# A change to a kernel

A Trainium2 kernel in raw Bass. Each change is traced through the code before it is run; then its result is given, and at the end why.

## The inputs

The reference program's inputs, by name, type and shape:

~~~text
x: float32 [1250, 512]
src: int32 [40000]
dst: int32 [40000]
L0_gnn_Wk: float32 [512, 256]
L0_gnn_bk: float32 [256]
L0_gnn_Wq: float32 [512, 256]
L0_gnn_bq: float32 [256]
L0_gnn_Wv: float32 [512, 256]
L0_gnn_bv: float32 [256]
L0_gnn_Wa: float32 [256, 512]
L0_gnn_ba: float32 [512]
L0_gnn_Wf: float32 [512, 512]
L0_gnn_bf: float32 [512]
L0_mix_Wq: float32 [512, 512]
L0_mix_bq: float32 [512]
L0_mix_Wk: float32 [512, 512]
L0_mix_bk: float32 [512]
L0_mix_Wv: float32 [512, 512]
L0_mix_bv: float32 [512]
L0_mix_Wo: float32 [512, 512]
L0_mix_bo: float32 [512]
L0_ffn_ln1_g: float32 [512]
L0_ffn_ln1_b: float32 [512]
L0_ffn_Wr: float32 [512, 64]
L0_ffn_codebook: float32 [64, 64]
L0_ffn_W1: float32 [64, 512, 256]
L0_ffn_b1: float32 [64, 256]
L0_ffn_W2: float32 [64, 256, 512]
L0_ffn_b2: float32 [64, 512]
L0_ffn_Ws1: float32 [512, 1024]
L0_ffn_bs1: float32 [1024]
L0_ffn_Ws2: float32 [1024, 512]
L0_ffn_bs2: float32 [512]
L0_ffn_ffln_g: float32 [512]
L0_ffn_ffln_b: float32 [512]
L0_ffn_Wf1: float32 [512, 256]
L0_ffn_bf1: float32 [256]
L0_ffn_Wf2: float32 [256, 512]
L0_ffn_bf2: float32 [512]
~~~

## The kernel

This version passes the check below. Parts that the changes do not touch are left out, as marked.

~~~python
from contextlib import ExitStack
import numpy as np
import concourse.bass as bass
from concourse import mybir
F32 = mybir.dt.float32
F32R = mybir.dt.float32r
BF16 = mybir.dt.bfloat16
F16 = mybir.dt.float16
I32 = mybir.dt.int32
U32 = mybir.dt.uint32
ALU = mybir.AluOpType
ACT = mybir.ActivationFunctionType
AX = mybir.AxisListType
N, D, P = 1250, 512, 125
T = N // P
KD = D // 128
# ... lines 17 to 44 left out
ROWS = {"mbk": 0, "mbv": 1, "mbo": 2, "gbf": 3, "bs2": 4, "bf2": 5, "gbv": 6}
class Turns:
# ... lines 47 to 55 left out
    def bank(self, name, i):
        g = self.place[name][i]
        ring, base, first = self.of[g]
        return base + (g - first) % ring
# ... lines 60 to 63 left out
    def filled(self, name, i):
        return self.place[name][i] + 1
    def read(self, g):
        return self.who[g], self.who[:g + 1].count(self.who[g])
    def group_read(self, name, i):
        return self.read(self.place[name][i])
TURNS = Turns((6, 0, [
    ("xnT", ["act", "dve"] * 2), ("mix_q", ["act"] * 2), ("xnT", ["act", "dve"]), ("mix_q", ["act"]),
    ("xnT", ["act", "dve"]), ("mix_q", ["act"]), ("xnT", ["act", "dve"]), ("mix_q", ["act"] * 8),
]), (4, 0, [
    ("mix_kv", ["dve"] * 20),
# ... lines 75 to 112 left out
def steps_before():
    after = {"mix_q": [0] * 4 + [1, 2] * 4, "mix_kv": [1, 2, 1, 2, 2, 1, 2, 1, 2, 2] * 2,
             "mix_wo": [2, 1, 2, 1, 2, 1, 2, 1, 2, 2], "gnn_qk": [1] * 12, "gnn_v": [1, 1, 1, 0, 1, 1, 1, 0, 1, 1]}
    table, n = {}, 0
    for name in ("mix_q", "mix_kv", "mix_wo", "gnn_qk", "gnn_v"):
# ... lines 118 to 123 left out
def parts_beside():
# ... lines 125 to 133 left out
    for part in parts:
        table[min(PAIRS0 - 1, done * PAIRS0 // total)].append(part)
        done += cost[part[0]]
# ... lines 137 to 141 left out
def block_kernel(nc, A, out):
    ctx = ExitStack()
    with ctx:
# ... lines 145 to 148 left out
        def sem(name):
            return ctx.enter_context(nc.semaphore(name))
# ... lines 151 to 188 left out
        def ph(name, shape, dt, kb):
            return at(name, shape, dt, G + kb * KB)
        xs = ph("xs", [P, T, D], F32, 0)
        xn = ph("xn", [P, T, D], F32, 20)
        xnT = ph("xnT", [128, KD, N], F32, 40)
        gW = ph("gW", [128, 3, KD, HEADS * DK], F32, 60)
        mW = ph("mW", [128, 3, KD, D], F32, 72)
        mWo = ph("mWo", [128, KD, D], F32, 72)
        V = ph("V", [P, T, HEADS // 2, 3, DK], F32, 80)
        qT = ph("qT", [128, KD, N], F32, 0)
        eq = ph("eq", [128, 2, 500], F32, 96)
# ... lines 200 to 207 stand in the diff
        moT = ph("moT", [128, KD, N], F32, 0)
        fqk = ph("fqk", [128, 2, N], F32, 20)
        qk_hi = ph("qk_hi", [128, 2, N], F32R, 0)
        qk_lo = ph("qk_lo", [128, 2, N], F32R, 10)
        e_i = ph("e_i", [P, 2, EC], I32, 96)
        e_h = ph("e_h", [P, 2, EC], I32, 98.5)
        e_f = ph("e_f", [P, 2, EC], F32, 101)
        ends = ph("ends", [P, 2, GE], F32, 104.25)
        key = ph("key", [P, EC], F32, 104.875)
        low = ph("low", [P, EC], F16, 106.125)
        iotaW = ph("iotaW", [P, WN], F16, 106.75)
# ... lines 219 to 271 left out
        ones = ph("ones", [P, P], BF16, 126.75)
# ... lines 273 to 294 left out
        ps = ctx.enter_context(nc.psum_tensor("ps", [128, 8 * 512], F32))
        def bank(b, n, p=128, off=0):
            return ps[0:p, b * 512 + off:b * 512 + off + n]
# ... lines 298 to 300 left out
        def scores_of(n, w):
            o = (n % 3) * 1024
            return ps[0:P, o:o + 1024].rearrange("p (j n) -> p j n", j=2)[:, :, 0:w]
# ... lines 304 to 313 left out
        st_in = [sem(f"st_in{i}") for i in range(4)]
        w1_in = [sem(f"w1_in{u}") for u in range(4)]
        w2_in = [sem(f"w2_in{u}") for u in range(4)]
        consts = sem("consts")
        filled = sem("filled")
        act_read, dve_read = sem("act_read"), sem("dve_read")
        ln_var, ln_std = sem("ln_var"), sem("ln_std")
        y_var, y_std, f_var, f_std = sem("y_var"), sem("y_std"), sem("f_var"), sem("f_std")
        xy_kept, bf2_added = sem("xy_kept"), sem("bf2_added")
        xn_made, xr_set, xr_made = sem("xn_made"), sem("xr_set"), sem("xr_made")
        rs_made = sem("rs_made")
        feat_q = sem("feat_q")
# ... lines 326 to 332 stand in the diff
        cx_zero = sem("cx_zero")
        oh_made, c_sum, c_read = sem("oh_made"), sem("c_sum"), sem("c_read")
        levels_made, cx_made = sem("levels_made"), sem("cx_made")
        s_made, s_exp, att_made, att_used = sem("s_made"), sem("s_exp"), sem("att_made"), sem("att_used")
        head_kept = sem("head_kept")
        st_used = sem("st_used")
        wr_scaled, hT_scaled, hT_scaled2 = sem("wr_scaled"), sem("hT_scaled"), sem("hT_scaled2")
        z_made, z_out = sem("z_made"), sem("z_out")
        gap_made, gap_exp, m_made = sem("gap_made"), sem("gap_exp"), sem("m_made")
        comb_made, slots_made = sem("comb_made"), sem("slots_made")
        blocks_made, base_kept, passed_made, owner_made = sem("blocks_made"), sem("base_kept"), sem("passed_made"), sem("owner_made")
        gat_made = sem("gat_made")
# ... lines 345 to 357 left out
        def row(name, n=D):
            return rows[0:P, ROWS[name], 0:n]
        PARTS = [(0, 112), (112, P)]
        @blk.sync
        def _(sp):
            x_v = A["x"].rearrange("(t p) d -> p t d", p=P)
            for i in range(5):
                if i == 3:
                    sp.dma_start(mW[:, 0], A["mWqT"].rearrange("(p k) n -> p k n", k=KD)).then_inc(mwq_in, 16)
                for a, b in PARTS:
                    sp.dma_start(xs[a:b, 2 * i:2 * i + 2, :], x_v[a:b, 2 * i:2 * i + 2, :]).then_inc(x_in[i], 16)
            for name, j in ROWS.items():
                sp.dma_start(rows[:, j, :], A["rows"][j:j + 1, :].partition_broadcast(128)).then_inc(rows_in, 16)
            for j, w in enumerate(("mWkT", "mWvT")):
                sp.dma_start(mW[:, 1 + j], A[w].rearrange("(p k) n -> p k n", k=KD)).then_inc(mwkv_in, 16)
            for j, w in enumerate(("gWq", "gWk", "gWv")):
                sp.dma_start(gW[:, j], A[w].rearrange("(p k) n -> p k n", k=KD)).then_inc(gw_in, 16)
# ... lines 375 to 381 stand in the diff
                sp.wait_ge(qk_out[i], 32)
            for h in range(HEADS):
                if h == 4:
                    sp.wait_ge(filled, TURNS.filled("cT", 29))
                    sp.dma_start(Wa_s[:, :, :], A["Wa"].rearrange("(k p) n -> p k n", p=128)).then_inc(waf_in, 16)
                if h >= 4:
                    sp.wait_ge(st_used, h // 2 - 1)
                for j in range(4):
                    d = h * DK
                    sp.dma_start(Kst[32 * j:32 * j + 32, h % 4, :].bitcast(F32), qk_d[1, j // 2, d:d + DK, :]).then_inc(st_in[h % 4], 16)
                    sp.dma_start(Qst[32 * j:32 * j + 32, h % 4, 0:N].bitcast(F32), qk_d[0, j % 2, d:d + DK, :]).then_inc(st_in[h % 4], 16)
# ... lines 393 to 396 left out
            sp.wait_ge(filled, TURNS.filled("gnn_f", 9))
# ... lines 398 to 401 left out
            sp.wait_ge(act_read, TURNS.group_read("hT", 7)[1])
            sp.wait_ge(dve_read, TURNS.group_read("hT", 9)[1])
# ... lines 404 to 438 left out
            for t in range(T):
                sp.wait_ge(dve_read, TURNS.group_read("f2", t)[1])
# ... lines 441 to 445 left out
        def _(gp):
# ... lines 447 to 449 left out
            gp.drain()
            nc.gpsimd.affine_select(out=ident[:, :], in_=ident[:, :], compare_op=ALU.not_equal, fill=1.0,
                                    base=0, pattern=[[-1, 128]], channel_multiplier=1)
            gp.drain().then_inc(consts, 1)
            nc.gpsimd.iota(iotaW[:, :], pattern=[[1, NB], [NB, W]], base=0, channel_multiplier=0,
                           allow_small_or_imprecise_dtypes=True)
            nc.gpsimd.iota(iotaL[:, :, :], pattern=[[1, 128], [0, EG]], base=0, channel_multiplier=0,
                           allow_small_or_imprecise_dtypes=True)
            nc.gpsimd.memset(Cx[:, CX_DVE:, :], 0.0)
            gp.drain().then_inc(cx_zero, 1)
            for t in range(T):
                gp.wait_ge(rs_made, t // 2 + 1)
                nc.gpsimd.tensor_scalar(XR[:, t, :], xs[:, t, :], r1[:, t:t + 1], nb[:, t:t + 1], ALU.mult, ALU.add).then_inc(xr_set, 1)
            gp.wait_ge(ends_local, 1)
            nc.gpsimd.partition_all_reduce(ends[:, :, :].rearrange("p a g -> p (a g)"), gm[:, :, :].rearrange("p a g -> p (a g)"),
                                           P, bass.bass_isa.ReduceOp.max)
# ... lines 466 to 473 stand in the diff
            for t in range(T):
                nc.gpsimd.tensor_tensor(XR[:, t, :], XR[:, t, :], row("mbo"), ALU.add).then_inc(xr_made, 1)
            for i in range(4):
                gp.wait_ge(split_made, i + 1)
                w, m = i // 2, i % 2
                gp.dma_start(qk_d[w, 0, 128 * m:128 * m + 128, :], qk_hi[:, i % 2, :].bitcast(F32)).then_inc(qk_out[i], 16)
                gp.dma_start(qk_d[w, 1, 128 * m:128 * m + 128, :], qk_lo[:, i % 2, :].bitcast(F32)).then_inc(qk_out[i], 16)
            z_v = z_d.rearrange("(t p) d -> t p d", p=P)
            for t in range(T):
                gp.wait_ge(z_made, t + 1)
                gp.dma_start(z_v[t], yz[:, t, :]).then_inc(z_out, 16)
            nc.gpsimd.iota(iotaE_i[:, :], pattern=[[1, E]], base=0, channel_multiplier=0)
            gp.wait_ge(z_out, 16 * T)
            gp.wait_ge(act_read, TURNS.group_read("hT", 7)[1])
            gp.wait_ge(dve_read, TURNS.group_read("hT", 9)[1])
# ... lines 489 to 496 left out
            nc.gpsimd.memset(ones[:, :], 1.0)
            nc.gpsimd.memset(triS[:, :], 1.0)
            nc.gpsimd.memset(Zg[:, :, :], 0.0)
            gp.drain()
            nc.gpsimd.tensor_copy(iotaE[:, :], iotaE_i[:, :])
            nc.gpsimd.affine_select(out=ltri[:, :], in_=ones[:, :], compare_op=ALU.is_gt, fill=0.0,
# ... lines 503 to 505 left out
            nc.gpsimd.affine_select(out=triI[:, :], in_=ones[0:E, 0:E], compare_op=ALU.is_ge, fill=0.0,
                                    base=0, pattern=[[1, E]], channel_multiplier=-1)
            gp.drain().then_inc(consts, 1)
            gp.drain().then_inc(idxg_made, PAIRS0 - 2)
            gp.drain().then_inc(idxs_made, PAIRS0 - 2)
            gp.wait_ge(filled, TURNS.filled("rT", 2))
            for k in range(KD):
                nc.gpsimd.tensor_scalar(hT[:, k, 500:], hT[:, k, 500:], col("g1", k), col("b1ln", k), ALU.mult, ALU.add).then_inc(hT_scaled2, 1)
            def wait_alone(s, value, j):
                gp.wait_ge(s, value)
                nc.gpsimd.tensor_tensor(carry[:, j, :], eps[0:1, :], eps[0:1, :], ALU.add)
            def gather(u, idx):
                gp.indirect_dma_start(out=Zg[:, u, :], out_offset=None, in_=z_d,
                                      in_offset=bass.IndirectOffsetOnAxis(ap=idx, axis=0),
                                      bounds_check=N - 1, oob_is_err=False).then_inc(zg_in[u], 16)
            def scatter(u, idx):
                gp.indirect_dma_start(out=y_d, out_offset=bass.IndirectOffsetOnAxis(ap=idx, axis=0),
                                      in_=eo[:, u, :], in_offset=None,
                                      bounds_check=N * TOPK - 1, oob_is_err=False).then_inc(y_out[u], 16)
            gp.wait_ge(gat_made, 1)
            gather(0, gat[:, 0:1])
            gather(1, gat[:, 1:2])
            for p in range(PAIRS0):
                gp.wait_ge(tr_done, p + 1)
                gather(p % 2, gat[:, p + 2:p + 3])
                if p:
                    gp.wait_ge(e_read, p)
                    scatter((p - 1) % 2, lst[:, p - 1:p])
                if 2 <= p < 2 + T:
                    t = p - 2
                    gp.wait_ge(xy_kept, T)
                    nc.gpsimd.tensor_tensor(XR[:, t, :], XR[:, t, :], row("bf2"), ALU.add).then_inc(bf2_added, 1)
            H = gp.value_load(last[0:1, 0:1], min_val=PAIRS0 // 2 - 1, max_val=NP // 2 - 1)
            with gp.If(H > PAIRS0 // 2 - 1):
                with gp.Fori(PAIRS0 // 2 - 1, H) as h:
# ... lines 541 to 554 left out
            for t in range(T):
                gp.wait_ge(yt_used, t + 1)
                nc.gpsimd.tensor_tensor(XR[:, t, :], XR[:, t, :], HM[:, t, :], ALU.add).then_inc(xs_made, 1)
            for u in range(2):
                wait_alone(zg_in[u], 16 * H + 32, 0)
                gp.drain()
        @blk.vector
        def _(v):
            V_ = nc.vector
            def reads(name, i):
                v.wait_ge(filled, TURNS.filled(name, i))
            def stats(src, mvt, tiles, made):
                for t in tiles:
                    V_.bn_stats(st[:, t, :], src[:, t, :])
# ... lines 569 to 576 left out
            def normalise(dst, src, mvt, t):
                return V_.tensor_scalar(dst, src, mvt[:, t, 0:1], rs[:, t:t + 1], ALU.subtract, ALU.mult)
# ... lines 579 to 582 left out
            def x_scales(i):
                v.wait_ge(ln_std, i + 1)
                p = slice(2 * i, 2 * i + 2)
                V_.reciprocal(rs[:, p], rs[:, p])
                v.drain()
                V_.scalar_tensor_tensor(nb[:, p].unsqueeze(2), mv[:, p, 0:1], -1.0, rs[:, p].unsqueeze(2), ALU.mult, ALU.mult)
                V_.tensor_scalar(r1[:, p], rs[:, p], 1.0, None, ALU.add)
                v.drain().then_inc(rs_made, 1)
            def xnT_read(t):
                reads("xnT", t)
                V_.tensor_copy(xnT[:, :, t * P:t * P + P],
                               bank(TURNS.bank("xnT", t), 4 * P).rearrange("p (k n) -> p k n", k=4)).then_inc(dve_read, 1)
            def feature(i):
# ... lines 596 to 598 left out
                V_.scalar_tensor_tensor(qT[:, m, o:o + n], eq[:, i % 2, 0:n], 1.0, rq[:, i % 2, 0:n],
                                        ALU.min, ALU.add).then_inc(qT_made, 1)
# ... lines 601 to 623 left out
            V_.scalar_tensor_tensor(key[:, :], e_f[:, 1, :], float(NB), e_f[:, 0, :], ALU.mult, ALU.add)
# ... lines 625 to 631 left out
            V_.scalar_tensor_tensor(key[:, :].rearrange("p (g j) -> p g j", j=EG), ends[:, 1, :].unsqueeze(2).to_broadcast([P, GE, EG]),
                                    float(NB), key[:, :].rearrange("p (g j) -> p g j", j=EG), ALU.mult, ALU.add)
            V_.tensor_scalar(place_f[:, :], ends[0:1, 1, :], -1.0, None, ALU.mult)
            V_.tensor_tensor(gm[0:1, 0, :], ends[0:1, 0, :], ends[0:1, 1, :], ALU.add)
# ... lines 636 to 639 left out
            V_.tensor_scalar(gm[0:1, 1, 1:2], gm[0:1, 1, 0:1], 3277.0, 65536.0, ALU.mult, ALU.add)
# ... lines 641 to 645 left out
            def one_hots(s, k):
                V_.tensor_tensor(ohA[:, s, :, :], iotaL[:, :, :], low[:, bass.ds(k, EG)].unsqueeze(1).to_broadcast([P, 128, EG]), ALU.is_equal)
# ... lines 648 to 650 left out
            def add_counts(b, o):
                V_.tensor_tensor(Cx[:, :, bass.ds(o, W)], Cx[:, :, bass.ds(o, W)],
                                 bank(b, WN).rearrange("p (q r) -> p q r", q=NB), ALU.add).then_inc(c_read, 1)
# ... lines 654 to 660 left out
            def counted_before(name, i, part=slice(None)):
                for g in STEPS[name, i][part]:
# ... lines 663 to 673 left out
            xnT_read(9)
            feature(3)
            v.wait_ge(cx_zero, 1)
            for i in range(4, 12):
                counted_before("mix_q", i)
                feature(i)
            v.wait_ge(rows_in, 16 * len(ROWS))
            v.wait_ge(consts, 2)
            v.wait_ge(qT_made, 12)
            for t in range(T):
                counted_before("mix_kv", 2 * t, slice(0, 1))
# ... lines 685 to 708 stand in the diff
            for t in range(T):
                pairs = []
                for i in range(2):
                    reads("mix_o", 2 * t + i)
                    pairs.append(bank(TURNS.bank("mix_o", 2 * t + i), 260, P).rearrange("p (k n) -> p k n", k=2))
                    V_.tensor_scalar(zt[:, t % 2, 4 * i:4 * i + 4].rearrange("p (k h) -> p k h", k=2), pairs[i][:, :, 128:130],
                                     1e-6, None, ALU.add)
                v.drain()
                V_.reciprocal(zt[:, t % 2, :], zt[:, t % 2, :])
                v.drain()
                for i in range(2):
                    V_.tensor_tensor(mo[:, t, 256 * i:256 * i + 256].rearrange("p (k h d) -> p k h d", k=2, h=2),
                                     pairs[i][:, :, 0:128].rearrange("p k (h d) -> p k h d", h=2),
                                     zt[:, t % 2, 4 * i:4 * i + 4].rearrange("p (k h) -> p k h", k=2).unsqueeze(3).to_broadcast([P, 2, 2, 64]),
                                     ALU.mult).then_inc(dve_read, 1)
            for t in range(T):
# ... lines 725 to 727 left out
                V_.tensor_tensor(XR[:, t, :], bank(TURNS.bank("mix_wo", t), D, P), XR[:, t, :], ALU.add).then_inc(dve_read, 1)
            for i in range(4):
                for c in range(3):
                    counted_before("gnn_qk", 3 * i + c)
                    v.wait_ge(act_read, TURNS.group_read("gnn_qk", 3 * i + c)[1])
# ... lines 733 to 736 left out
                V_.tensor_tensor(qk_lo[:, i % 2, :], fqk[:, i % 2, :], qk_hi[:, i % 2, :].bitcast(F32), ALU.subtract)
# ... lines 738 to 742 left out
            for t in range(T):
                reads("gnn_v", t)
                V_.tensor_tensor(V[:, t, :, 0:3:2, :], bank(TURNS.bank("gnn_v", t), HEADS * DK, P).rearrange("p (h j d) -> p h j d", j=2, d=DK),
                                 row("gbv", HEADS * DK).rearrange("p (h j d) -> p h j d", j=2, d=DK), ALU.add).then_inc(dve_read, 1)
# ... lines 747 to 752 left out
            with v.If(L > 1):
                with v.Fori(1, L) as l:
                    v.drain()
                    V_.tensor_scalar(key[:, :], key[:, :], -float(WN), None, ALU.add)
                    V_.tensor_scalar(place_f[:, :], place_f[:, :], float(W), float(N), ALU.add, ALU.min)
# ... lines 758 to 767 left out
            for u in range(1, 30, 2):
                t, part = divmod(u, 3)
                n = 128 * (4, 4, 2)[part]
                reads("cT", u)
                V_.tensor_copy(C[:, t, 512 * part:512 * part + n], bank(TURNS.bank("cT", u), n, P)).then_inc(dve_read, 1)
            v.drain()
            v.wait_ge(act_read, TURNS.group_read("cT", 28)[1])
            V_.memset(ps[:, 6 * 512:].rearrange("p (b n) -> p b n", b=2)[:, :, THIRDS[2][1]:WIDE], 1.0)
            v.drain()
            def keep_heads(i, step):
                pair, (o, w) = i // 3, THIRDS[i % 3]
                w32 = w + -w % 32
                if step < 2:
                    if step == 0:
                        v.wait_ge(att_used, T * i + T)
                    c = slice(224 * step, (224, w32)[step])
                    V_.transpose(sumsT[:, c], sums_of(i, 0, 128, w32)[:, c])
                elif step == 2:
                    v.drain()
                    V_.tensor_scalar(dens[:, 0:w32 // 32], sumsT[:, 0:w32:32], TINY, None, ALU.add)
                    v.drain()
                    V_.reciprocal(dens[:, 0:w32 // 32], dens[:, 0:w32 // 32])
                elif step < 5:
                    if step == 3:
                        v.drain()
                    c = slice(7 * (step - 3), (7, w32 // 32)[step - 3])
                    V_.transpose(rden[:, 32 * c.start:32 * c.stop].rearrange("p (b q) -> p b q", q=32),
                                 dens[:, c].unsqueeze(2).to_broadcast([128, c.stop - c.start, 32]))
                else:
# ... lines 797 to 800 left out
                    c = slice(208 * half, (208, w)[half])
# ... lines 802 to 805 left out
            for n in range(SETS * T):
# ... lines 807 to 810 left out
                V_.tensor_tensor(att[:, n % 3, :, 0:w], scores_of(n, w), C[:, s, o:o + w].unsqueeze(1).to_broadcast([P, 2, w]), ALU.mult).then_inc(att_made, 1)
# ... lines 812 to 815 left out
            def spread(src, mvt, t, made):
                V_.bn_stats(st[:, t, :], src)
# ... lines 818 to 820 left out
            def norm_tile(dst, src, mvt, t, std):
# ... lines 822 to 824 left out
                return normalise(dst, src, mvt, t)
            for t in range(T + 1):
                if t < T:
                    reads("gnn_f", t)
                    V_.tensor_tensor(tf[:, t % 2, :], bank(TURNS.bank("gnn_f", t), D, P), row("gbf"), ALU.add).then_inc(dve_read, 1)
                    v.drain()
                    V_.scalar_tensor_tensor(XR[:, t, :], tf[:, t % 2, :], 0.0, XR[:, t, :], ALU.max, ALU.add)
                    v.drain()
                    spread(XR[:, t, :], mv, t, y_var)
                if t:
# ... lines 835 to 838 left out
                    V_.tensor_scalar(r1[:, t - 1:t], rr[:, t - 1, 0:1], 1.0, None, ALU.add)
                    V_.tensor_scalar(yz[:, t - 1, :], XR[:, t - 1, :], mv[:, t - 1, 0:1], rr[:, t - 1, 1:2],
                                     ALU.subtract, ALU.mult).then_inc(z_made, 1)
            for t in (8, 9):
                reads("hT", t)
                V_.tensor_copy(hT[:, :, t * P:t * P + P], bank(TURNS.bank("hT", t), KD * P).rearrange("p (k n) -> p k n", k=KD)).then_inc(dve_read, 1)
            V_.tensor_scalar(row("bs2"), row("bs2"), 0.25, None, ALU.mult)
            for i in range(2):
                reads("logit", i)
                V_.tensor_scalar(prob[:, 5 * i:5 * i + 5, :], bank(TURNS.bank("logit", i), 5 * E, P).rearrange("p (t e) -> p t e", t=5),
                                 1 / 0.7, None, ALU.mult).then_inc(dve_read, 1)
# ... lines 850 to 853 left out
            V_.tensor_tensor(sm[:, 2, :].unsqueeze(2), top8[:, :, 1:2], top8[:, :, 0:1], ALU.subtract).then_inc(gap_made, 1)
# ... lines 855 to 859 left out
            v.wait_ge(consts, 3)
            for k, M in ((0, M1), (1, M2)):
                V_.tensor_tensor(M[:, :, :], iotaE[:, :].unsqueeze(1).to_broadcast([P, T, E]),
                                 sm[:, 3 + k, :].unsqueeze(2).to_broadcast([P, T, E]), ALU.is_equal)
            v.drain()
            V_.tensor_tensor(Mb[:, :, :], M1[:, :, :], M2[:, :, :], ALU.add)
            v.drain().then_inc(m_made, 1)
            v.wait_ge(gap_exp, 1)
            V_.tensor_scalar(sm[:, 2, :], sm[:, 1, :], 1.0, None, ALU.add)
# ... lines 869 to 871 left out
            V_.reciprocal(wtop[:, :, 0:1], sm[:, 2, :].unsqueeze(2))
            V_.tensor_copy(idh[:, :, :], idw[:, :, :])
            v.drain()
            V_.tensor_tensor(wtop[:, :, 1:2], wtop[:, :, 0:1], sm[:, 1, :].unsqueeze(2), ALU.mult)
# ... lines 876 to 879 left out
            V_.tensor_tensor(prob[:, :, :], prob[:, :, :], tmpr[:, :, :], ALU.add)
# ... lines 881 to 884 left out
            V_.tensor_scalar(blkI[:, :], bank(TURNS.bank("rank", 0), P, E), float(R - 1), None, ALU.add).then_inc(dve_read, 1)
# ... lines 886 to 890 left out
            for i in range(2):
                reads("rank", 1 + i)
                V_.tensor_copy(rankS[:, 5 * i:5 * i + 5, :], bank(TURNS.bank("rank", 1 + i), 5 * E, P).rearrange("p (t e) -> p t e", t=5)).then_inc(dve_read, 1)
# ... lines 894 to 896 left out
            V_.tensor_copy(ends_s[:, :], bank(b, 1, E, E + 1)).then_inc(dve_read, 1)
            v.drain()
            V_.tensor_scalar(passed[:, :], iotaB[:, :], ends_s[:, 0:1], None, ALU.is_ge)
            V_.tensor_tensor(starts_s[:, :], ends_s[:, :], nblk[:, 0:1], ALU.subtract)
            v.drain()
            V_.scalar_tensor_tensor(mine[:, :], iotaB[:, :], starts_s[:, 0:1], passed[:, :], ALU.is_ge, ALU.subtract)
            V_.tensor_tensor(rankS[:, :, :], rankS[:, :, :], base_s[:, 0:E].unsqueeze(1).to_broadcast([P, T, E]), ALU.add)
            v.drain().then_inc(passed_made, 1)
            for k, M in ((0, M1), (1, M2)):
                V_.tensor_tensor(tmpr[:, :, :], M[:, :, :], rankS[:, :, :], ALU.mult)
                v.drain()
                V_.tensor_reduce(posf[:, k, :], tmpr[:, :, :], axis=AX.X, op=ALU.add)
                v.drain()
                if k == 0:
# ... lines 911 to 913 left out
                    V_.tensor_copy(b1T[:, :, :], bank(b, 2 * NB_MAX, 128, NB_MAX).rearrange("p (m n) -> p m n", m=2)).then_inc(dve_read, 1)
                    V_.tensor_scalar(last_i[:, :], base_s[0:1, E:E + 1], 1.0 / R, -1.0, ALU.mult, ALU.add)
# ... lines 916 to 925 left out
            V_.tensor_tensor(slots[:, :, 0, :], iotaQ[:, :].unsqueeze(1).to_broadcast([P, TOPK * T, NP]),
                             posh[:, 1, :].unsqueeze(2).to_broadcast([P, TOPK * T, NP]), ALU.is_equal)
            V_.tensor_tensor(rowhot[:, :, :], iotaR[:, :].unsqueeze(1).to_broadcast([P, TOPK * T, 128]),
                             posh[:, 0, :].unsqueeze(2).to_broadcast([P, TOPK * T, 128]), ALU.is_equal)
            v.drain()
            for j in range(2):
                V_.tensor_tensor(slots[:, :, 1 + j, :], slots[:, :, 0, :], idh[:, j, :].unsqueeze(2).to_broadcast([P, TOPK * T, NP]), ALU.mult)
            v.drain().then_inc(slots_made, 1)
            def shared_sum(t):
                reads("shared", t)
                V_.scalar_tensor_tensor(HM[:, t, :], bank(TURNS.bank("shared", t), D, P), 0.25, row("bs2"), ALU.mult, ALU.add).then_inc(dve_read, 1)
            def rows_turned(p, u):
                v.wait_ge(tr_done, p + 1)
                at_least(v, h_done, p - 1)
                for k in range(KD):
                    i = V_.tensor_scalar(hgT[:, u, k, :], bank(u, 128, 128, k * 128), col("g1", k), col("b1ln", k), ALU.mult, ALU.add)
# ... lines 942 to 948 left out
            V_.tensor_scalar(lf[:, :], bank(b, NP), -float(NOBODY), float(NOBODY), ALU.mult, ALU.add)
            v.drain()
            V_.tensor_tensor(lf[:, :], lf[:, :], bank(b, NP, 128, NP), ALU.add)
            v.drain()
            V_.tensor_tensor(lst[:, 0:NP], lf[:, :], bank(b, NP, 128, 2 * NP), ALU.add).then_inc(dve_read, 1)
# ... lines 954 to 957 left out
            V_.tensor_tensor(bf1F[:, :], bank(TURNS.bank("fb", 0), 2), col("bf1", 0, 2), ALU.add).then_inc(dve_read, 1)
# ... lines 959 to 962 left out
            for p in range(PAIRS0):
                rows_turned(p + 1, (p + 1) % 2)
                hidden_kept(p, p % 2)
                for name, t, part in BESIDE[p]:
                    if name == "shared" and part == 2:
# ... lines 968 to 974 left out
            def output(t):
# ... lines 976 to 979 left out
                V_.tensor_tensor(outS[:, t % 4, :], bank(TURNS.bank("f2", t), D, P), XR[:, t, :], ALU.add).then_inc(dve_read, 1)
            def weighed(tiles, k):
                for t in tiles:
                    if k == 0:
                        v.wait_ge(yt_in[t % YB], 16 * len(PARTS) * (t // YB + 1))
                    i = V_.scalar_tensor_tensor(HM[:, t, :], Yt[:, t % YB, k, :], wtop[:, t, k:k + 1], HM[:, t, :], ALU.mult, ALU.add)
# ... lines 986 to 988 left out
            def scales(g):
                p = slice(NORMS[g][0], NORMS[g][-1] + 1)
# ... lines 991 to 1015 left out
        def _(a):
            S_ = nc.scalar
            def reads(name, i):
                a.wait_ge(filled, TURNS.filled(name, i))
            for j, w in enumerate(("src", "dst")):
# ... lines 1021 to 1023 left out
            def x_std(i):
                a.wait_ge(ln_var, i + 1)
                S_.activation(rs[:, 2 * i:2 * i + 2].unsqueeze(2), mv[:, 2 * i:2 * i + 2, 1:2], ACT.Sqrt, bias=eps[:, :]).then_inc(ln_std, 1)
# ... lines 1027 to 1033 left out
            def features(i):
                c, m = divmod(i, KD)
                n = CHUNKS[c][1]
                reads("mix_q", i)
                if i >= 2:
                    a.wait_ge(qT_made, i - 1)
                b = bank(TURNS.bank("mix_q", i), n)
# ... lines 1041 to 1043 left out
            a.wait_ge(consts, 1)
# ... lines 1045 to 1056 left out
            a.wait_ge(ends_local, 1)
            features(0)
            features(1)
            xnT_read(4)
            x_norm(4)
            features(2)
            xnT_read(6)
            xnT_read(8)
            for i in range(3, 12):
                features(i)
            a.wait_ge(qT_made, 12)
            for t in range(T):
# ... lines 1069 to 1075 stand in the diff
                reads("moT", t)
                S_.copy(moT[:, :, t * P:t * P + P], bank(TURNS.bank("moT", t), 4 * P).rearrange("p (k n) -> p k n", k=4)).then_inc(act_read, 1)
            for i in range(4):
                for c, (o, n) in enumerate(CHUNKS):
                    reads("gnn_qk", 3 * i + c)
                    if i >= 2 and c == 0:
                        a.wait_ge(split_made, i - 1)
                    S_.activation(fqk[:, i % 2, o:o + n], bank(TURNS.bank("gnn_qk", 3 * i + c), n), ACT.Identity,
                                  bias=col("gbq" if i < 2 else "gbk", i % 2)).then_inc(act_read, 1)
            for u in range(0, 30, 2):
                t, part = divmod(u, 3)
                n = 128 * (4, 4, 2)[part]
                reads("cT", u)
                S_.copy(C[:, t, 512 * part:512 * part + n], bank(TURNS.bank("cT", u), n, P)).then_inc(act_read, 1)
# ... lines 1090 to 1137 left out
            def shared_hidden(i):
                c, g = divmod(i, 4)
                if c >= 2 and g == 0:
                    a.wait_ge(filled, TURNS.filled("shared", 2 * c - 3))
# ... lines 1142 to 1167 left out
            for p in range(PAIRS0):
# ... lines 1169 to 1171 left out
                for name, i, part in BESIDE[p]:
                    if name == "hidden" and part == 1:
# ... lines 1174 to 1192 left out
            def stds(g):
                p = slice(NORMS[g][0], NORMS[g][-1] + 1)
                a.wait_ge(f_var, g + 1)
                S_.activation(rs[:, p], mv[:, p, 1], ACT.Sqrt, bias=eps[:, :]).then_inc(f_std, 1)
            def normed(g):
                a.wait_ge(rz_made, g + 1)
                for t in NORMS[g]:
                    if t >= 4:
                        a.wait_ge(filled, TURNS.filled("fT", t - 4))
# ... lines 1202 to 1219 left out
        def _(pe):
            MM = nc.tensor.matmul
            def turn(name, i):
                g = TURNS.before(name, i)
                if g is not None:
                    who, count = TURNS.read(g)
                    pe.wait_ge(act_read if who == "act" else dve_read, count)
                return TURNS.bank(name, i)
            def read_by_now(name, i):
                who, count = TURNS.group_read(name, i)
                pe.wait_ge(act_read if who == "act" else dve_read, count)
            def x_transposed(tiles):
                for t in tiles:
# ... lines 1233 to 1236 left out
                    i.then_inc(filled, 1)
            pe.wait_ge(consts, 1)
            x_transposed(range(4))
            read_by_now("xnT", 2)
            read_by_now("xnT", 3)
            pe.wait_ge(mwq_in, 16)
            def counts(s, b):
                for j in range(EG):
                    i = MM(bank(b, WN), ohA[:, s, :, j], ohB[:, s, j, :], start=j == 0, stop=j == EG - 1)
# ... lines 1246 to 1252 left out
            for c, (o, n) in enumerate(CHUNKS):
                if c:
                    read_by_now("xnT", (0, 6, 8)[c])
                    read_by_now("xnT", (0, 7, 9)[c])
                for m in range(KD):
                    b = turn("mix_q", KD * c + m)
                    for k in range(KD):
                        i = MM(bank(b, n), mW[:, 0, k, m * 128:m * 128 + 128], xnT[:, k, o:o + n], start=k == 0, stop=k == KD - 1)
                    i.then_inc(filled, 1)
                    count_after("mix_q", KD * c + m)
                    if c == 0 and m:
# ... lines 1264 to 1274 stand in the diff
                    if t < 2:
                        read_by_now("mix_q", 8 + 2 * t + w)
                    b = turn("mix_kv", 2 * t + w)
                    for k in range(KD):
                        i = MM(bank(b, D, P), xnT[:, k, t * P:t * P + P], mW[:, 1 + w, k, :], start=k == 0, stop=k == KD - 1)
                    i.then_inc(filled, 1)
                    count_after("mix_kv", 2 * t + w)
# ... lines 1282 to 1288 stand in the diff
            for k in range(KD):
                i = MM(bank(b, 1, E), Wr_s[:, k, :], col("b1ln", k), start=k == 0, stop=k == KD - 1)
            i.then_inc(filled, 1)
            pe.wait_ge(kvb_made, 1)
            pe.wait_ge(qT_made, 12)
            for t in range(T):
                for i in range(2):
                    b = turn("mix_o", 2 * t + i)
                    for j in range(2):
                        k = MM(bank(b, 130, P, 130 * j), qT[:, 2 * i + j, t * P:t * P + P], kvb[:, 2 * i + j, :], start=True, stop=True)
                    k.then_inc(filled, 1)
            for t in range(T):
                read_by_now("mix_o", 2 * t + 1)
# ... lines 1302 to 1304 left out
                i.then_inc(filled, 1)
            pe.wait_ge(mwo_in, 16)
            for t in range(T):
                read_by_now("moT", t)
                b = turn("mix_wo", t)
                for k in range(KD):
                    i = MM(bank(b, D, P), moT[:, k, t * P:t * P + P], mWo[:, k, :], start=k == 0, stop=k == KD - 1)
                i.then_inc(filled, 1)
                count_after("mix_wo", t)
            pe.wait_ge(gw_in, 48)
            for i in range(4):
                for c, (o, n) in enumerate(CHUNKS):
                    b = turn("gnn_qk", 3 * i + c)
                    for k in range(KD):
                        j = MM(bank(b, n), gW[:, i // 2, k, (i % 2) * 128:(i % 2) * 128 + 128], xnT[:, k, o:o + n], start=k == 0, stop=k == KD - 1)
                    j.then_inc(filled, 1)
                    count_after("gnn_qk", 3 * i + c)
            for t in range(T):
                b = turn("gnn_v", t)
                for k in range(KD):
                    i = MM(bank(b, HEADS * DK, P), xnT[:, k, t * P:t * P + P], gW[:, 2, k, :], start=k == 0, stop=k == KD - 1)
                i.then_inc(filled, 1)
# ... lines 1327 to 1336 left out
            for u in range(30):
                t, part = divmod(u, 3)
                b = turn("cT", u)
                for j in range((4, 4, 2)[part]):
                    i = nc.tensor.transpose(bank(b, 128, P, 128 * j), Cx[:, 4 * part + j, P * t:P * t + P], ident[:, :])
                i.then_inc(filled, 1)
            for u in range(26, 30):
                read_by_now("cT", u)
            def scores(n):
# ... lines 1346 to 1348 left out
                for j in range(2):
# ... lines 1350 to 1352 left out
                    k = MM(scores_of(n, w)[:, j, :], Kst[:, h % 4, s * P:s * P + P], Qst[:, h % 4, o:o + w], start=True, stop=True)
# ... lines 1354 to 1356 left out
            def sums(n):
# ... lines 1358 to 1361 left out
                for j in range(2):
                    k = MM(sums_of(i, 64 * j, 64, w), V[:, s, pair, j:j + 2, :], att[:, n % 3, j, 0:w],
                           start=s == 0, stop=s == T - 1, skip_group_check=True)
# ... lines 1365 to 1373 left out
            def z_transposed(tiles):
                for t in tiles:
# ... lines 1376 to 1379 left out
                    i.then_inc(filled, 1)
            pe.wait_ge(head_kept, SETS - 1)
            pe.wait_ge(waf_in, 32)
            for c, (o, n) in enumerate(CHUNKS):
                if c == 1:
                    pe.wait_ge(head_kept, SETS)
                for m in range(KD):
                    b = turn("gnn_a", KD * c + m)
                    for k in range(2):
                        i = MM(bank(b, n), Wa_s[:, k, m:D:KD], aggT[:, k, o:o + n], start=k == 0, stop=k == 1)
                    i.then_inc(filled, 1)
                if c == 2:
                    z_transposed(range(6))
                for t in range(o // P, (o + n) // P):
                    b = turn("gnn_f", t)
                    for k in range(KD):
                        if t == o // P:
                            read_by_now("gnn_a", KD * c + k)
                        i = MM(bank(b, D, P), h1T[:, k, t * P:t * P + P], Wf_s[:, k, :], start=k == 0, stop=k == KD - 1)
                    i.then_inc(filled, 1)
            pe.wait_ge(wr_scaled, 1)
            def router(c, t):
                o, n = CHUNKS[c]
                read_by_now("hT", t)
                b = turn("rT", c)
                for k in range(KD):
                    i = MM(bank(b, n, E), Wr_s[:, k, :], hT[:, k, o:o + n], start=k == 0, stop=k == KD - 1)
                i.then_inc(filled, 1)
# ... lines 1408 to 1411 left out
            read_by_now("rT", 2)
            for c in range(2):
                b = turn("logit", c)
                for t in range(5):
                    i = MM(bank(b, E, P, t * E), rTs[:, (5 * c + t) * P:(5 * c + t + 1) * P], cbT_s[:, :], start=True, stop=True)
                i.then_inc(filled, 1)
            pe.wait_ge(ws1_in, 16)
            pe.wait_ge(hT_scaled, 1)
            def shared_hidden(i, half):
# ... lines 1421 to 1424 left out
                for k in range(KD):
                    j = MM(bank(b, 250, 128, 250 * half), Ws1_s[:, k, (2 * g + half) * 128:(2 * g + half + 1) * 128],
                           hT[:, k, c * 250:c * 250 + 250], start=k == 0, stop=k == KD - 1)
                if half:
                    j.then_inc(filled, 1)
            def shared_rows(t, third):
                if third == 0:
                    if t == 0:
                        pe.wait_ge(ws2_in, 16)
                    read_by_now("hidden", 4 * (t // 2) + 3)
                    b = turn("shared", t)
                    MM(bank(b, D, P), combT[:, t * P:t * P + P], b2_s[:, :], start=True, stop=False)
                b = TURNS.bank("shared", t)
                for k in ((0, 1), (2, 3, 4), (5, 6, 7))[third]:
                    i = MM(bank(b, D, P), hsT[:, t // 2 % 2, k, (t % 2) * P:(t % 2) * P + P], Ws2_s[:, k, :], start=False, stop=k == DSH // 128 - 1)
                if third == 2:
                    i.then_inc(filled, 1)
# ... lines 1442 to 1448 left out
            for q in range(T):
                i = MM(bank(b, P, E), Mb[:, q, :], ones[:, 0:P], start=q == 0, stop=q == T - 1)
            i.then_inc(filled, 1)
            for c in range(2):
                b = turn("rank", 1 + c)
                for t in range(5 * c, 5 * c + 5):
                    o = (t - 5 * c) * E
                    for q in range(t + 1):
                        i = MM(bank(b, E, P, o), (ltri if q == t else ones)[:, :], Mb[:, q, :], start=q == 0, stop=q == t)
                i.then_inc(filled, 1)
            pe.wait_ge(blocks_made, 1)
            b = turn("base", 0)
            MM(bank(b, E + 1, P), nblk[:, :], triS[:, :], start=True, stop=True)
            MM(bank(b, 1, E, E + 1), triI[:, :], nblk[:, 0:1], start=True, stop=True).then_inc(filled, 1)
# ... lines 1463 to 1465 left out
            MM(bank(b, NB_MAX, P), ones[0:E, 0:P], passed[:, :], start=True, stop=True)
            pe.wait_ge(b1_in, 16)
            for m in range(2):
                i = MM(bank(b, NB_MAX, 128, (1 + m) * NB_MAX), b1_s[:, m:DFF:2], mine[:, :], start=True, stop=True)
            i.then_inc(filled, 1)
            whole_hidden(3)
            pe.wait_ge(comb_made, 1)
            for c, (t0, n) in enumerate(((0, 4), (4, 4), (8, 2))):
# ... lines 1474 to 1476 left out
                i.then_inc(filled, 1)
# ... lines 1478 to 1480 left out
            for n in range(TOPK * T):
                i = MM(bank(b, 3 * NP), rowhot[:, n, :], slots[:, n, :, :].rearrange("p s q -> p (s q)"), start=n == 0, stop=n == TOPK * T - 1)
            i.then_inc(filled, 1)
# ... lines 1484 to 1486 left out
            for m in range(2):
                for k in range(KD):
                    i = MM(bank(b, 1, 128, m), Wf1_s[:, k, m:DFF:2], col("bfln", k), start=k == 0, stop=k == KD - 1)
            i.then_inc(filled, 1)
            read_by_now("combT", 2)
            read_by_now("hidden", 5)
            read_by_now("list", 0)
            read_by_now("fb", 0)
# ... lines 1495 to 1500 left out
            def hidden(p, g, u):
# ... lines 1502 to 1505 left out
                for k in range(KD):
                    for j in range(2):
                        i = MM(bank(2, DFF, 128, DFF * u)[R * j:R * j + R], hgT[:, u, k, R * j:R * j + R], W1[2 * u + j][:, k, :],
                               start=k == 0, stop=k == KD - 1, skip_group_check=True)
# ... lines 1510 to 1516 left out
            def result(p, g, u):
# ... lines 1518 to 1521 left out
                for m in range(2):
                    for j in range(2):
                        i = MM(bank(4 + u, D)[R * j:R * j + R], ehT[:, u, m, R * j:R * j + R], W2[2 * u + j][:, m, :],
                               start=m == 0, stop=m == 1, skip_group_check=True)
                i.then_inc(e_done, 1)
            transposes(0, 0, 0)
            for p in range(PAIRS0):
# ... lines 1529 to 1533 left out
                for name, i, part in BESIDE[p]:
                    if name == "hidden":
                        shared_hidden(i, part)
                    else:
                        shared_rows(i, part)
# ... lines 1539 to 1557 left out
            def f_transposed(c):
                for t in (2 * c, 2 * c + 1):
# ... lines 1560 to 1563 left out
                    i.then_inc(filled, 1)
            def f1(c):
                read_by_now("fT", 2 * c + 1)
                for m in range(2):
                    b = turn("f1", 2 * c + m)
                    for k in range(KD):
                        i = MM(bank(b, 2 * P), Wf1_s[:, k, m:DFF:2], fT[:, k, 2 * c * P:2 * c * P + 2 * P], start=k == 0, stop=k == KD - 1)
                    i.then_inc(filled, 1)
            def f2(c):
                read_by_now("f1", 2 * c + 1)
                for t in (2 * c, 2 * c + 1):
                    b = turn("f2", t)
                    for k in range(2):
                        i = MM(bank(b, D, P), f1T[:, k, t * P:t * P + P], Wf2_s[:, k, :], start=k == 0, stop=k == 1)
                    i.then_inc(filled, 1)
# ... lines 1579 to 1583 left out
            for c in range(1, T // 2):
                f_transposed(c)
                if c == 1:
                    read_by_now("shared", 9)
# ... lines 1588 to 1590 left out
def kernel(**inputs):
# ... lines 1592 to 1605 left out
    arrays = {
        "x": g["x"], "cols": cols, "rows": rows,
        "src": g["src"].reshape(EC, P).T, "dst": g["dst"].reshape(EC, P).T,
# ... lines 1609 to 1620 left out
~~~

## The check

Each version is built for the chip and then run in the instruction-level simulator with its race detector on. The run must end, and the outputs must be finite and agree with the reference within bounds. A version can fail by a data race, a semaphore race, a deadlock, NaN or inf, wrong values, a read of memory that it has not written, or a refusal by the build. The simulator fills memory that was never written with NaN and refuses most reads of bytes that still belong to an earlier tile.

## Change 1, to the kernel above

~~~diff
--- before.py
+++ after.py
@@ -200,8 +200,12 @@
         rq = ph("rq", [128, 2, 500], F32, 100)
         tk = ph("tk", [P, 2, D], F32, 96)
         ek = ph("ek", [P, 2, D], F32, 100)
-        kf = ph("kf", [P, 2, D], F32, 34)
-        vt = ph("vt", [P, 2, KD, 129], F32, 20)
+        kf = ph("kf", [P, 2, D], F32, 24)
+        vt = ph("vt", [P, 2, D], F32, 20)
+        vhl = ph("vhl", [P, 2, 2, D], F32R, 28)
+        khl = ph("khl", [P, 2, 2, D], F32R, 72)
+        kacc = ph("kacc", [P, D], F32, 36)
+        kone = ph("kone", [P, 2], F32, 38)
         kvb = ph("kvb", [128, KD, 130], F32, 96)
         zt = ph("zt", [P, 2, HEADS], F32, 99)
         mo = ph("mo", [P, T, D], F32, 20)
@@ -326,7 +330,7 @@
         qT_made = sem("qT_made")
         tk_made, ek_made, kf_made = sem("tk_made"), sem("ek_made"), sem("kf_made")
         kv_summed, kvb_made = sem("kv_summed"), sem("kvb_made")
-        kv_used = sem("kv_used")
+        kv_used, kv_split, kacc_made = sem("kv_used"), sem("kv_split"), sem("kacc_made")
         split_made = sem("split_made")
         qk_out = [sem(f"qk_out{i}") for i in range(4)]
         ends_local, ends_made = sem("ends_local"), sem("ends_made")
@@ -375,7 +379,7 @@
             sp.dma_start(Wr_s[:, :, :], A["Wr"].rearrange("(p k) n -> p k n", k=KD)).then_inc(small_in, 16)
             sp.dma_start(cbT_s[:, :], A["cbT"]).then_inc(small_in, 16)
             sp.dma_start(b2_s[:, :], A["b2"]).then_inc(small_in, 16)
-            sp.wait_ge(filled, TURNS.filled("mix_q", 11))
+            sp.wait_ge(kv_used, T - 1)
             sp.dma_start(mWo[:, :, :], A["mWoT"].rearrange("(k p) n -> p k n", p=128)).then_inc(mwo_in, 16)
             sp.wait_ge(cx_made, 1)
             for i in range(4):
@@ -466,8 +470,25 @@
             gp.drain().then_inc(ends_made, 1)
             gp.wait_ge(act_read, TURNS.group_read("xnT", 8)[1])
             gp.wait_ge(dve_read, TURNS.group_read("xnT", 9)[1])
-            nc.gpsimd.memset(vt[:, :, :, 128:129], 1.0)
+            nc.gpsimd.memset(kone[:, :], 1.0)
+            nc.gpsimd.memset(kacc[:, :], 0.0)
             gp.drain().then_inc(consts, 1)
+            gp.wait_ge(filled, TURNS.filled("mix_q", 11))
+            for t in range(T - 1):
+                u = t % 2
+                gp.wait_ge(dve_read, TURNS.group_read("mix_kv", 2 * t + 1)[1])
+                if t >= 2:
+                    gp.wait_ge(kv_used, t - 1)
+                nc.gpsimd.tensor_copy(vhl[:, u, 0, :], vt[:, u, :])
+                gp.drain()
+                nc.gpsimd.tensor_tensor(vhl[:, u, 1, :], vt[:, u, :], vhl[:, u, 0, :].bitcast(F32), ALU.subtract)
+                gp.wait_ge(kf_made, t + 1)
+                nc.gpsimd.tensor_copy(khl[:, u, 0, :], kf[:, u, :])
+                gp.drain()
+                nc.gpsimd.tensor_tensor(khl[:, u, 1, :], kf[:, u, :], khl[:, u, 0, :].bitcast(F32), ALU.subtract)
+                gp.drain().then_inc(kv_split, 1)
+                nc.gpsimd.tensor_tensor(kacc[:, :], kacc[:, :], kf[:, u, :], ALU.add)
+                gp.drain().then_inc(kacc_made, 1)
             gp.wait_ge(rows_in, 16 * len(ROWS))
             gp.wait_ge(xr_set, T)
             gp.wait_ge(kv_summed, 1)
@@ -685,24 +706,34 @@
                 reads("mix_kv", 2 * t)
                 V_.tensor_tensor(tk[:, t % 2, :], bank(TURNS.bank("mix_kv", 2 * t), D, P), row("mbk"), ALU.add).then_inc(tk_made, 1)
                 if t >= 2:
-                    v.wait_ge(kv_used, t - 1)
+                    v.wait_ge(kv_split, t - 1)
                 counted_before("mix_kv", 2 * t, slice(1, None))
                 counted_before("mix_kv", 2 * t + 1, slice(0, 1))
                 reads("mix_kv", 2 * t + 1)
-                V_.tensor_tensor(vt[:, t % 2, :, 0:128], bank(TURNS.bank("mix_kv", 2 * t + 1), D, P).rearrange("p (k n) -> p k n", k=KD),
-                                 row("mbv").rearrange("p (k n) -> p k n", k=KD), ALU.add).then_inc(dve_read, 2)
+                V_.tensor_tensor(vt[:, t % 2, :], bank(TURNS.bank("mix_kv", 2 * t + 1), D, P), row("mbv"), ALU.add).then_inc(dve_read, 2)
                 v.wait_ge(ek_made, t + 1)
                 V_.scalar_tensor_tensor(kf[:, t % 2, :], ek[:, t % 2, :], 1.0, kf[:, t % 2, :], ALU.min, ALU.add).then_inc(kf_made, 1)
                 counted_before("mix_kv", 2 * t + 1, slice(1, None))
-            v.wait_ge(kv_summed, 1)
             V_.memset(kvb[:, :, :], 0.0)
-            v.drain()
+            v.wait_ge(kacc_made, T - 1)
+            v.drain()
+            V_.tensor_tensor(kacc[:, :], kacc[:, :], kf[:, (T - 1) % 2, :], ALU.add)
+            v.drain().then_inc(kacc_made, 1)
+            v.wait_ge(kv_used, T)
             for p in range(KD):
-                src = ps[:, (4 + p // 2) * 512 + (p % 2) * 129:(4 + p // 2) * 512 + (p % 2) * 129 + 129]
                 for j in range(2):
                     a = 64 * j
-                    V_.tensor_copy(kvb[a:a + 64, p, a:a + 64], src[a:a + 64, a:a + 64])
-                    V_.tensor_copy(kvb[a:a + 64, p, 128 + j:129 + j], src[a:a + 64, 128:129])
+                    V_.tensor_copy(kvb[a:a + 64, p, a:a + 64], ps[a:a + 64, (4 + p // 2) * 512 + 256 * (p % 2) + a:(4 + p // 2) * 512 + 256 * (p % 2) + a + 64])
+            v.drain()
+            for p in range(KD):
+                for j in range(2):
+                    a = 64 * j
+                    o = (4 + p // 2) * 512 + 256 * (p % 2) + 128 + a
+                    V_.tensor_tensor(kvb[a:a + 64, p, a:a + 64], ps[a:a + 64, o:o + 64], kvb[a:a + 64, p, a:a + 64], ALU.add)
+            v.wait_ge(kv_summed, 1)
+            for j in range(2):
+                a = 64 * j
+                V_.tensor_copy(kvb[a:a + 64, :, 128 + j:129 + j], ps[a:a + 64, 3 * 512:3 * 512 + KD].unsqueeze(2))
             v.drain().then_inc(kvb_made, 1)
             reads("rb", 0)
             V_.tensor_copy(rb_s[:, :], bank(TURNS.bank("rb", 0), 1, E)).then_inc(dve_read, 1)
@@ -1069,7 +1100,7 @@
                 a.wait_ge(tk_made, t + 1)
                 if t >= 2:
                     a.wait_ge(kf_made, t - 1)
-                    a.wait_ge(kv_used, t - 1)
+                    a.wait_ge(kacc_made, t - 1)
                 S_.activation(ek[:, t % 2, :], tk[:, t % 2, :], ACT.Exp)
                 S_.activation(kf[:, t % 2, :], tk[:, t % 2, :], ACT.Relu).then_inc(ek_made, 1)
             for t in range(T):
@@ -1264,11 +1295,20 @@
                         x_transposed((2 * m + 2, 2 * m + 3))
             pe.wait_ge(mwkv_in, 32)
             def sum_kv(t):
-                pe.wait_ge(kf_made, t + 1)
-                read_by_now("mix_kv", 2 * t + 1)
-                for p in range(KD):
-                    i = MM(bank(4 + p // 2, 129, 128, (p % 2) * 129), kf[:, t % 2, p * 128:p * 128 + 128], vt[:, t % 2, p, :],
-                           start=t == 0 and p % 2 == 0, stop=t == T - 1 and p % 2 == 1, skip_group_check=True)
+                if t < T - 1:
+                    pe.wait_ge(kv_split, t + 1)
+                    for p in range(KD):
+                        c = slice(128 * p, 128 * p + 128)
+                        for part in range(2):
+                            i = MM(bank(4 + p // 2, 256, 128, 256 * (p % 2)), khl[:, t % 2, part, c], vhl[:, t % 2, :, c],
+                                   start=t == 0 and p % 2 == 0 and part == 0, stop=False, skip_group_check=True)
+                else:
+                    pe.wait_ge(kf_made, t + 1)
+                    read_by_now("mix_kv", 2 * t + 1)
+                    for p in range(KD):
+                        c = slice(128 * p, 128 * p + 128)
+                        i = MM(bank(4 + p // 2, 128, 128, 256 * (p % 2)), kf[:, t % 2, c], vt[:, t % 2, c],
+                               start=False, stop=p % 2 == 1, skip_group_check=True)
                 i.then_inc(kv_used, 1)
             for t in range(T):
                 for w in range(2):
@@ -1282,7 +1322,11 @@
                 if t:
                     sum_kv(t - 1)
             sum_kv(T - 1)
-            pe.drain().then_inc(kv_summed, 1)
+            pe.wait_ge(kacc_made, T)
+            pe.wait_ge(consts, 2)
+            for p in range(KD):
+                i = MM(bank(3, 1, 128, p), kacc[:, 128 * p:128 * p + 128], kone[:, 0:1], start=True, stop=True)
+            i.then_inc(kv_summed, 1)
             pe.wait_ge(small_in, 48)
             pe.wait_ge(cols_in, 16)
             b = turn("rb", 0)
~~~

### Trace

1. Hunks in order.
   - Buffers: kf moves to 24, vt becomes [P,2,D] at 20, and vhl (28), khl (72), kacc (36) and kone (38) are new.
   - Semaphores kv_split and kacc_made are new.
   - Sync: the mWo load waits for kv_used 9 in place of mix_q 11.
   - GpSimd: kone and kacc memsets, then a nine-trip split loop.
   - Vector: vt write, waits, kvb assembly from banks 4, 5 and 3.
   - Scalar: kf reuse waits on kacc_made.
   - PE: sum_kv uses F32R for tiles 0 to 8 and F32 for tile 9. Key sums go to bank 3, and kv_summed now rides on a matmul.

2. Bytes. vt is 2*512*4 = 4096, so 20 to 24; kf is 24 to 28; vhl is 8192, so 28 to 36; kacc is 36 to 38; kone is 8 bytes at 38. khl is 8192, so 72 to 80, exactly mW[:,0]. No two new buffers meet. Could one-hot tiles declared in left-out lines lie in 24 to 34? mo fills 20 to 40 and is followed by more counting ("mix_wo", "gnn_qk" steps), so a one-hot buffer there would already be destroyed in the base code.

3. Old contents of 20 to 40 are xn. The memsets follow waits for the reads of xnT 8 and xnT 9, which come after every transpose. PE completes matmuls in order, so xn is dead. vhl and khl are first written after `gp.wait_ge(filled, TURNS.filled("mix_q", 11))`, the last reader of mW[:,0]. Scalar writes kf after features(11) has read mix_q 11. All earlier owners are finished.

4. mWo over khl. `sp.wait_ge(kv_used, T - 1)` is 9, reached by sum_kv(8), the last reader of khl. GpSimd's own khl accesses for tile 8 are drained before kv_split 9, which sum_kv(8) waited for. Tile 9 never touches khl. The load is ordered.

5. Split loop, t=0: GpSimd waits for mix_kv 1's dve_read, which the vt write raises by 2, matching two "dve" groups. It copies vhl high, drains, subtracts, waits kf_made 1, does the same for khl, drains, and sets kv_split 1. kacc is added and drained, giving kacc_made 1. At t=2, kv_used 1 says sum_kv(0) finished with slot 0. At t=8, kv_used 7 covers tile 6, the previous slot-0 owner. Each read-after-write on this engine has a drain, and partitions match core to core.

6. Does a producer overwrite too early? Vector at t=2 writes vt slot 0 after kv_split 1. At t=9, kv_split 8 covers tile 7 in slot 1. Scalar at t=2 writes kf slot 0 after kacc_made 1; at t=9 it waits for 8, again tile 7. kacc_made follows both khl reads and the kacc add, so replacing kv_used there loses nothing: PE reads kf and vt directly only for tile 9, after which the loop makes no more writes.

7. Cycle check. PE in trip t runs mix_kv 2t and 2t+1, then sum_kv(t-1), needing kv_split t. GpSimd gives that after kf_made t, made in Vector's trip t-1, and after kv_used t-2 from sum_kv(t-3). Vector in trip t needs kv_split t-1, from GpSimd tile t-2. All arrows point backwards. PE's count steps for trip t still precede sum_kv(t-1). At the end, sum_kv(9) needs kf_made 10 and mix_kv 19 read. Vector needs kacc_made 9, gives 10, then waits kv_used 10; PE meets that without Vector's tenth kacc_made. No loop closes.

8. kacc_made has two incrementers: GpSimd nine times, then Vector once after waiting for 9. Scalar waits for at most 8 and PE waits for 10, so no threshold is ambiguous. consts keeps one increment at the same place, so PE's consts 2 means kone is set, and later consts 3 is unchanged.

9. kvb memset moved ahead of kv_summed. kvb is 2080 bytes at 96, over tk slot 0 and the start of slot 1. Scalar's last tk reads precede ek_made 10, which Vector waited for in trip 9. The memset is drained before use. kf tile 9 is drained before the kacc add.

10. Banks 4 and 5. Each p takes 256 columns, at 0 or 256, filling 512. At t=0, p=0, part 0 starts and clears the bank; part 1 finds bits set and adds. p=1, part 0 finds its columns clear and overwrites; part 1 adds. This agrees with the Trainium skill's PSUM page on has_written. The first 128 columns hold (khi+klo)*vhi, the next (khi+klo)*vlo. Tile 9 adds full F32 to the first half. Vector copies base+a and adds base+128+a, with a drain between and one PSUM input each, which is the correct total.

11. Bank 3. The ring of four puts mix_kv 3, 7, ..., 19 there. Vector's read of 19 precedes kacc_made 10. Four start=True matmuls write columns 0 to 3; clearing bits leaves data, and none accumulates. Output is [128,1] per p, and `ps[a:a + 64, 3*512:3*512+KD].unsqueeze(2)` is [64,4,1], equal to the destination. PE next uses the rb bank: its ring entry is left out, but the group after mix_kv 19 would be bank 0. mix_o waits kvb_made. Vector reads 4 and 5 while PE writes 3, so no shared bank.

12. Removed drain: kv_summed now sits on the last matmul. Matmuls complete in program order and engine-attached increments fire at completion, per the Trainium skill's PSUM page. mo overwrites kacc and vt only after kv_used 10 and kv_summed.

13. Legality. F32R outputs by copy and subtraction with `.bitcast(F32)` mirror the qk_hi and qk_lo pattern, now on GpSimd and in SBUF only. Both matmul operands are F32R. The moving view [P,2,128] has 256 elements against a [128,256] output; whether the builder accepts differing ranks is not shown, and the Trainium skill does not say. Splitting both factors keeps nearly F32 accuracy.

14. Ranking: no ordering or value fault follows from the printed lines. The riskiest new access is khl over mW[:,0] and then mWo, closed by the mix_q 11 wait and kv_used 9. The residual risk is builder acceptance of GpSimd F32R writes or the 3-D moving operand. The forecast is a pass.

Verdict before the run: it passes the check (chance of passing: 77 in 100).

### Result

The version passed the check.

## Why change 1 passed

A near version was refused by the build:

~~~text
AssertionError: matmul output free dimension mismatch: expected 125 (rhs free dimension), but got 1
  line 1662, in kernel: block_kernel(nc, A, out)
  line 1250, in block_kernel: @blk.tensor
  line 1328, in _: i = MM(bank(3, 1, 128, p), kacc[:, 128 * p:128 * p + 128], ones[:, :], start=True, stop=True)
~~~

From that version to this one:

~~~diff
--- before.py
+++ after.py
@@ -206,5 +206,5 @@
         khl = ph("khl", [P, 2, 2, D], F32R, 72)
         kacc = ph("kacc", [P, D], F32, 36)
-        ones = ph("ones", [P, 1], F32, 38)
+        kone = ph("kone", [P, 2], F32, 38)
         kvb = ph("kvb", [128, KD, 130], F32, 96)
         zt = ph("zt", [P, 2, HEADS], F32, 99)
@@ -471,5 +471,5 @@
             gp.wait_ge(act_read, TURNS.group_read("xnT", 8)[1])
             gp.wait_ge(dve_read, TURNS.group_read("xnT", 9)[1])
-            nc.gpsimd.memset(ones[:, :], 1.0)
+            nc.gpsimd.memset(kone[:, :], 1.0)
             nc.gpsimd.memset(kacc[:, :], 0.0)
             gp.drain().then_inc(consts, 1)
@@ -1326,5 +1326,5 @@
             pe.wait_ge(consts, 2)
             for p in range(KD):
-                i = MM(bank(3, 1, 128, p), kacc[:, 128 * p:128 * p + 128], ones[:, :], start=True, stop=True)
+                i = MM(bank(3, 1, 128, p), kacc[:, 128 * p:128 * p + 128], kone[:, 0:1], start=True, stop=True)
             i.then_inc(kv_summed, 1)
             pe.wait_ge(small_in, 48)
~~~

The riskiest spot is the key sum in bank 3. `MM(bank(3, 1, 128, p), kacc[:, 128 * p:128 * p + 128], kone[:, 0:1], start=True, stop=True)` needs a one-column moving operand, because its output is one column. The builder's message states the deciding rule: the output free dimension must equal the rhs free dimension.

The near version declared `ones = ph("ones", [P, 1], F32, 38)`, but the kernel later binds the same Python name with `ones = ph("ones", [P, P], BF16, 126.75)`. The engine functions stand after both lines and use the later binding. There `ones[:, :]` has P = 125 free columns, which is the "expected 125 ... but got 1" of the message. Its memset would likewise have gone to the BF16 buffer (not run).

The name `kone` is bound once in the printed lines, so `nc.gpsimd.memset(kone[:, :], 1.0)` fills the buffer that the matmul reads, after `pe.wait_ge(consts, 2)`.

The buffers hold too. `khl` takes the 8192 bytes of `mW[:, 0]` after the wait for `mix_q` 11, and `mWo` is loaded only after `kv_used` reaches T - 1 = 9, which follows the last read of `khl`.

On a chip. No chip run of this version is shown, and a pass in the simulator leaves that open.

The trace in hindsight. The forecast was right. Steps 4 to 8 decided it, with the slot counts (`kv_split` 8 at t = 9, `kv_used` 7 at t = 8) and the order of `khl` against `mWo`; step 11 has the right [128,1] output. The pass settles the doubt of step 13: the build takes the GpSimd F32R writes and the [P,2,128] moving view. Step 2 on one-hot buffers and step 11 on the rb bank rested on left-out lines. No step asked which binding the name of the ones column resolves to, the point where the near version failed.

To carry over. When a change adds a buffer to a kernel whose engine functions stand after all declarations, search for a later binding of the same Python name, and check each matmul's output width against the moving operand that the name finally denotes.
